# A change to a kernel

A Trainium2 kernel in raw Bass. Each change is traced through the code before it is run; then its result is given, and at the end why.

## The kernel

This version passes the check below. Parts that the changes do not touch are left out, as marked.

~~~python
import concourse.bass as bass
from concourse import mybir
from contextlib import ExitStack
ALU = mybir.AluOpType
ACT = mybir.ActivationFunctionType
AX = mybir.AxisListType
F32 = mybir.dt.float32
F32R = mybir.dt.float32r
BF16 = mybir.dt.bfloat16
U32 = mybir.dt.uint32
I32 = mybir.dt.int32
P = 128
NEG = -1.0e30
def xattn_moe_kernel(nc: bass.Bass, x, ctx, Wi, bi, Wf, bf, ln_scale, Wr, Wg, Wu, Wd, Wsg, Wsu, Wsd, Wse, out):
    B, S, H = x.shape
    NH = Wi.shape[1]
    DH = H // NH
    NE, _, F = Wg.shape
    FS = Wsg.shape[1]
    TOPK = 4
    CAP = 32
    TB = S // P
    NT = B * TB
    KC = H // P
    HC = NH // KC
    GH = 4
    NG = NH // GH
    UB = TB * NG
    NU = B * UB
    HP = 32
    FCH = [(c, min(P, FS - c)) for c in range(0, FS, P)]
    NF = len(FCH)
    EG = P // CAP
    NJ = NE // EG
# ... lines 35 to 41 stand in the diff
        at = [16512]
        def place(name, shape, dt, where=None):
            size = 2 if dt == BF16 else 4
            for n in shape[1:]:
                size *= n
            size = -(-size // 32) * 32
# ... lines 48 to 56 left out
        pick = place("pick", [P, NT, CAP * NE], BF16)
        qn = place("qn", [P, NT, H], F32, pick_at)
        wu_hi_at = at[0]
        wu_hi = place("wu_hi", [P, KC, 2, FS], F32R)
        wu_lo = place("wu_lo", [P, KC, 2, FS], F32R)
        wd_hi = place("wd_hi", [P, NF, H], F32R)
        wd_lo = place("wd_lo", [P, NF, H], F32R)
        wr_raw = place("wr_raw", [P, KC, RC], F32)
        wr_hi = place("wr_hi", [P, KC, RC], F32R)
        wr_lo = place("wr_lo", [P, KC, RC], F32R)
        x2t_hi = place("x2t_hi", [P, 2, KC, S], F32R)
        x2t_lo = place("x2t_lo", [P, 2, KC, S], F32R)
        x2w = place("x2w", [P, 2, TB, XW], F32)
        th = place("th", [P, 2, S], F32)
        s1 = place("s1", [P, 2, S], F32)
        hf = place("hf", [P, 2, S], F32)
        h_hi = place("h_hi", [P, 3, S], F32R)
        h_lo = place("h_lo", [P, 3, S], F32R)
        ident = place("ident", [P, P], F32)
# ... lines 76 to 78 left out
        ident_b = place("ident_b", [P, P], BF16)
        before_b = place("before_b", [P, P], BF16)
        ones_b = place("ones_b", [P, P], BF16)
        slot_no = place("slot_no", [P, CAP], BF16)
        expert_no = place("expert_no", [P, NE], F32)
        row_no = place("row_no", [P, NT, 2], BF16)
# ... lines 85 to 95 left out
        sel = place("sel", [P, TB, NE], F32)
        sel_b = place("sel_b", [P, TB, NE], BF16)
# ... lines 98 to 102 left out
        sofar = place("sofar", [P, NT + 1, NE], BF16)
        vt = place("vt", [P, TB, NE], F32)
        vb = place("vb", [P, TB, NE], BF16)
# ... lines 106 to 115 left out
        ctx_sb = place("ctx_sb", [P, NT, H], F32)
# ... lines 117 to 120 left out
        arg_r = place("arg_r", [51, 2, HC, S], BF16)
        arg_l = place("arg_l", [51, B, S], BF16)
        dd = place("dd", [P, 2, GH, P], F32)
        cc = place("cc", [P, 2, GH, P], F32)
        hT = place("hT", [P, 2, NG, P], F32)
        state = place("state", [P, 2, HC, HP], F32)
        qr = place("qr", [P, 2, P], F32)
        wv = place("wv", [P, 2, HC, HP], F32)
        headsel = place("headsel", [P, B, KC, P], F32)
# ... lines 130 to 132 left out
        causal = place("causal", [P, P], BF16)
# ... lines 134 to 143 left out
        rfac = place("rfac", [P, P], F32)
# ... lines 145 to 156 left out
        NS = len(slots_at)
# ... lines 158 to 160 left out
        NX = 4
# ... lines 162 to 171 left out
        bank = [es.enter_context(nc.psum_tensor(f"bank{n}", [P, 512], F32)) for n in range(8)]
        qk_ps, arg_ps, pv_ps, ht_ps, up_ps, down_ps, misc_ps = bank[0:2], bank[2], bank[3], bank[4], bank[5], bank[6], bank[7]
# ... lines 174 to 178 left out
        argl_in = [sem(f"argl_in{b}") for b in range(B)]
        argr_in = [sem(f"argr_in{c}") for c in range(KC)]
        slot_in = [sem(f"slot_in{n}") for n in range(NS)]
        rows_out = [sem(f"rows_out{b}") for b in range(B)]
        out_done = sem("out_done")
        xe_in = [sem(f"xe_in{n}") for n in range(NX)]
        names = ("dve_chain act_chain pool_chain pads_zero minus_ready vpads_ready ident_ready identb_ready rows_made heads_made selector_ready "
                 "masks_made routing_ready masks_ready ln1_stats ln1_rstd qn_ready "
                 "tposed t_evac gates_ready gates_ln_in gates_e gates_l a_ready fac_ready parts_ready fact_ready wtnm_ready gw_summed "
                 "vaug_ready wv_ready qbd_ready arg_ready d_ready qk_ready c_ready pv_done pv_evac ht_ready norm1 norm_rs "
                 "x_new ln2_stats ln2_rstd x2_ready st_ready state_ready x2t_ready x2hi_ready x2lo_ready logits_ready "
                 "lg_copied nmax_ready ex_ready sel_ready rw_ready excl_ready pick_ready idx_ready idx_added up_ready th_ready "
                 "h_ready hhi_ready hlo_ready downf_done base_ready wshared_ready wr_ready down_all idx_int "
                 "xet_ready xet_evac eup_ready eth_ready eh_ready eht_ready eht_evac edn_ready yhi_ready ylo_ready "
                 "back_ready back_evac comb_done acc_ready final_ready wslot_ready gate_th weight_hi").split()
        s = {n: sem(n) for n in names}
        block = es.enter_context(nc.Block())
        tail = FCH[-1][1]
        weight_parts = [(wr_raw[:, :, :], wr_hi[:, :, :], wr_lo[:, :, :])]
        weight_parts += [(stage_u[:, k, :, :], wu_hi[:, k, :, :], wu_lo[:, k, :, :]) for k in range(KC)]
        weight_parts += [(stage_d[:, 0:NF - 1, :], wd_hi[:, 0:NF - 1, :], wd_lo[:, 0:NF - 1, :]),
                         (stage_d[0:tail, NF - 1, :], wd_hi[0:tail, NF - 1, :], wd_lo[0:tail, NF - 1, :])]
        def unit(n):
            b, u = divmod(n, UB)
            i, g = divmod(u, NG)
            return b, i, g, g // (NG // KC), g % (NG // KC)
        def tok(b, i):
            return slice(b * S + i * P, b * S + (i + 1) * P)
        def tile_at(n, lag):
            for k in range(NT):
# ... lines 209 to 215 stand in the diff
            return bank[0] if n > NU and m % 2 else up_ps
# ... lines 217 to 224 stand in the diff
                sp.dma_start(x_sb[:, TB * b:TB * b + TB, :], x[b].rearrange("(i p) h -> p i h", p=P)).then_inc(x_in[b], 16)
                sp.dma_start(ctx_sb[:, TB * b:TB * b + TB, :], ctx[b].rearrange("(i p) h -> p i h", p=P)).then_inc(ctx_in[b], 16)
            load_batch(0)
            sp.wait_ge(s["pads_zero"], 3)
            with nc.allow_non_contiguous_dma(reason="rows of 16 gates"):
                sp.dma_start(gw[:, :, 0, 0:NH], Wi.rearrange("(k p) g -> p k g", p=P)).then_inc(gw_in, 16)
                sp.dma_start(gw[:, :, 1, 0:NH], Wf.rearrange("(k p) g -> p k g", p=P)).then_inc(gw_in, 16)
                for b in range(1, B):
                    load_batch(b)
                for b in range(B):
                    sp.dma_start(bias[32 * b:32 * b + NH, 0:1], bi.rearrange("(h a) -> h a", a=1)).then_inc(bias_in, 16)
                    sp.dma_start(bias[32 * b:32 * b + NH, 1:2], bf.rearrange("(h a) -> h a", a=1)).then_inc(bias_in, 16)
                sp.dma_start(wr_raw[:, :, 0:NE], Wr.rearrange("(k p) e -> p k e", p=P)).then_inc(wr_in, 16)
                sp.dma_start(wr_raw[:, :, NE:NE + 1], Wse.rearrange("(k p) e -> p k e", p=P)).then_inc(wr_in, 16)
# ... lines 239 to 252 left out
            def load_slot(j):
                n = j % NS
                sp.dma_start(we_up[n][:, :, 0, :, :], Wg[EG * j:EG * j + EG].rearrange("e (p k) f -> p e k f", k=KC)).then_inc(slot_in[n], 16)
                sp.dma_start(we_up[n][:, :, 1, :, :], Wu[EG * j:EG * j + EG].rearrange("e (p k) f -> p e k f", k=KC)).then_inc(slot_in[n], 16)
                sp.dma_start(we_dn[n][0:FK, :, :, :], Wd[EG * j:EG * j + EG].rearrange("e (p k) h -> p e k h", k=2)).then_inc(slot_in[n], 16)
            load_arg_l(0)
            sp.wait_ge(s["parts_ready"], 2)
            for part in range(3):
                sp.dma_start(arg_r[48 + part:49 + part, :, :, :], m_part[0:NH, part, :]).then_inc(argr_in[0], 16)
# ... lines 262 to 265 left out
            sp.wait_ge(s["wshared_ready"], 4)
            load_slot(0)
            for b in range(2, B):
                for c in range(KC):
                    load_arg_r(b, c)
            sp.wait_ge(s["pv_done"], NU)
# ... lines 272 to 278 stand in the diff
            for j in range(NS, NJ):
                sp.wait_ge(s["edn_ready"], j - NS + 1)
                load_slot(j)
            for q in range(4):
                sp.wait_ge(s["final_ready"], q + 1)
                b = (TB * q) // TB
                sp.dma_start(out[b].rearrange("(i p) h -> p i h", p=P), x_sb[:, TB * q:TB * q + TB, :]).then_inc(out_done, 16)
            sp.wait_ge(out_done, 64)
        @block.gpsimd
        def _(pool):
            count = [0]
            def link(ins):
                count[0] += 1
                ins.then_inc(s["pool_chain"], 1)
                pool.wait_ge(s["pool_chain"], count[0])
# ... lines 294 to 322 left out
                pool.tensor_tensor(wv[:, c, :, :], vaug[:, b % 2, 0, HC * c:HC * c + HC, :], w, ALU.mult).then_inc(s["wv_ready"], 1)
# ... lines 324 to 337 left out
                pool.tensor_tensor(lo, raw, hi.bitcast(F32), ALU.subtract).then_inc(s["wr_ready" if m == 0 else "wshared_ready"], 1)
            def gather(j):
                if j == 0:
                    pool.wait_ge(s["idx_int"], 1)
                    for b in range(B):
                        pool.wait_ge(rows_out[b], 16)
                    pool.wait_ge(s["pv_done"], NU)
                    pool.wait_ge(s["ht_ready"], NT)
                    pool.wait_ge(s["norm1"], NT)
                    pool.wait_ge(s["x_new"], NT)
                if j >= NX:
                    pool.wait_ge(s["xet_ready"], j - NX + 1)
                    pool.wait_ge(s["wslot_ready"], j - NX + 1)
                pool.indirect_dma_start(xe[:, j % NX, :], None, rows[:, :], bass.IndirectOffsetOnAxis(ap=idx[:, j:j + 1], axis=0)).then_inc(xe_in[j % NX], 16)
            for n in range(LAST + 1):
                k = (n - 5) // 4
                if n >= 5 and (n - 5) % 4 == 0 and k < NT:
                    pool.wait_ge(s["norm1"], k + 1)
                    pool.tensor_tensor(rs[:, k % 2, :], ssq[:, k % 2, :], mhalf[:, :], ALU.pow).then_inc(s["norm_rs"], 1)
                k = tile_at(n, 6)
                if k is not None:
                    pool.wait_ge(s["ln2_stats"], k + 1)
                    link(pool.tensor_scalar(rstd[:, k:k + 1], mv[:, k, 1:2], 1e-5, None, ALU.add))
                    pool.tensor_tensor(rstd[:, k:k + 1], rstd[:, k:k + 1], mhalf[:, 0:1], ALU.pow).then_inc(s["ln2_rstd"], 1)
                b, u = divmod(n, UB)
                if b + 1 < B and u in (5, 7):
# ... lines 364 to 378 stand in the diff
            count = [0]
            def link(ins):
                count[0] += 1
                ins.then_inc(s["act_chain"], 1)
                act.wait_ge(s["act_chain"], count[0])
            def build_qbd(b, g):
                c, r = divmod(g, NG // KC)
                if b > 0:
                    act.wait_ge(s["qk_ready"], UB * (b - 1) + NG + g + 1)
# ... lines 388 to 390 left out
            def weight_hi(m):
# ... lines 392 to 405 left out
            act.wait_ge(s["t_evac"], 2)
# ... lines 407 to 409 left out
            act.activation(nm[:, :], g1[:, :], ACT.Exp, scale=-1.0).then_inc(s["gates_e"], 1)
# ... lines 411 to 413 left out
            act.wait_ge(s["a_ready"], 1)
            act.activation(wfac[:, :], aa[:, 0:P], ACT.Exp, bias=negA0[:, :]).then_inc(s["fac_ready"], 1)
            act.activation(rfac[:, :], mm_[:, P:S], ACT.Exp, scale=-1.0, bias=mm_[:, P - 1:P]).then_inc(s["fac_ready"], 1)
            act.activation(nm[:, :], nm[:, :], ACT.Exp, scale=-1.0).then_inc(s["fac_ready"], 1)
            act.wait_ge(s["fact_ready"], 1)
            act.activation(wtnm[:, 1:3, :], ht_ps[:, P:3 * P].rearrange("p (a t) -> p a t", a=2), ACT.Copy, bias=1e-6).then_inc(s["wtnm_ready"], 1)
# ... lines 420 to 425 stand in the diff
                    if n >= 2:
                        act.wait_ge(s["c_ready"], n - 1)
                    act.activation(dd[:, n % 2, :, :], arg_ps[:, :].rearrange("p (h t) -> p h t", h=GH), ACT.Exp).then_inc(s["d_ready"], 1)
                if n < len(weight_parts):
                    weight_hi(n)
                b, g = divmod(n - 5, UB)
                if n >= 5 and b + 1 < B and g < NG:
                    build_qbd(b + 1, g)
                if n >= 4 and n % 4 == 0 and n // 4 - 1 < NT:
                    k = n // 4 - 1
                    act.wait_ge(s["pv_done"], 4 * k + 4)
                    if k >= 2:
                        act.wait_ge(s["ht_ready"], k - 1)
                    act.activation(hT[:, k % 2, :, :], pv_ps[:, :].rearrange("p (g t) -> p g t", g=NG), ACT.Copy).then_inc(s["pv_evac"], 1)
                bf_ = ffn_at(n, 1)
                if bf_:
                    b, f = bf_
                    m = NF * b + f
                    w = FCH[f][1]
                    act.wait_ge(s["h_ready"], m + 1)
# ... lines 446 to 451 stand in the diff
                    if b >= 2:
                        act.wait_ge(s["up_ready"], NF * (b - 1))
                        act.wait_ge(s["logits_ready"], b - 1)
                    act.activation(x2t_hi[:, b % 2, :, :], misc_ps[:, :].rearrange("p (c t) -> p c t", c=KC), ACT.Copy).then_inc(s["x2hi_ready"], 1)
                b = after_batch(n, 6, 4)
                if b is not None:
                    act.wait_ge(s["nmax_ready"], b + 1)
# ... lines 459 to 477 stand in the diff
            evacuate_rows(0)
            for j in range(-1, NJ):
                if j + 1 < NJ:
                    act.wait_ge(s["eup_ready"], j + 2)
                    if j >= 0:
                        act.wait_ge(s["eh_ready"], j + 1)
                    act.activation(eth[:, :], eup_ps[:, 0:F], ACT.Tanh, scale=0.5).then_inc(s["eth_ready"], 1)
                    if j + 2 < NJ:
                        evacuate_rows(j + 2)
                    act.wait_ge(s["back_ready"], j + 2)
                    if j >= 1:
                        act.wait_ge(s["comb_done"], j)
                    act.activation(back[:, (j + 1) % 2, :], back_ps[:, :].bitcast(BF16), ACT.Copy).then_inc(s["back_evac"], 1)
# ... lines 491 to 496 left out
        def _(pe):
            pe.wait_ge(s["ident_ready"], 1)
            for n in range(2 * B):
# ... lines 500 to 507 left out
                for c in range(KC):
                    for i in range(TB):
                        last = pe.transpose(bank[n % 4][:, (TB * c + i) * P:(TB * c + i + 1) * P], src[:, TB * b + i, c * P:(c + 1) * P], ident[:, :])
                last.then_inc(s["tposed"], 1)
            pe.wait_ge(s["gw_summed"], 1)
            for b in range(B):
                pe.wait_ge(s["t_evac"], 2 * b + 2)
                for gi in range(2):
                    for k in range(2 * KC):
                        src = qT if k < KC else ctxT
                        last = pe.matmul(misc_ps[32 * b:32 * b + 32, gi * S:(gi + 1) * S], gw[:, k, gi, :], src[:, k % KC, b * S:(b + 1) * S],
# ... lines 519 to 521 left out
            for a, src in enumerate((wfac[:, :], nm[:, 0:P], nm[:, P:S])):
                last = pe.transpose(ht_ps[:, a * P:(a + 1) * P], src, ident[:, :])
# ... lines 524 to 528 left out
            def values(n):
                b, i, g, c, r = unit(n)
                pe.wait_ge(s["c_ready"], n + 1)
                if g == 0 and n > 0:
                    pe.wait_ge(s["pv_evac"], n // 4)
                if g == 0:
                    pe.wait_ge(s["vaug_ready"], b + 1)
                o = pv_ps[:, g * P:(g + 1) * P]
                if i == 1:
                    pe.wait_ge(s["state_ready"], KC * b + c + 1)
                    pe.matmul(o, state[:, c, GH * r:GH * r + GH, :].rearrange("p h e -> p (h e)"), qr[:, c, :], start=True, stop=False, skip_group_check=True)
                for h in range(GH):
                    last = pe.matmul(o[32 * h:32 * h + 32, :], vaug[:, b % 2, i, GH * g + h, :], cc[:, n % 2, h, :],
                                     start=(i == 0), stop=True, skip_group_check=True)
                last.then_inc(s["pv_done"], 1)
            def keys_queries(n):
                b, i, g, c, r = unit(n)
                if i == 0:
                    pe.wait_ge(s["qbd_ready"], NG * b + g + 1)
                if n >= 2:
# ... lines 549 to 664 stand in the diff
                    pe.wait_ge(s["idx_added"], B)
                else:
                    pe.wait_ge(s["xet_evac"], j)
                xv = xe[:, j % NX, 0:H].rearrange("p (m k) -> p k m", k=KC)
                for k in range(KC):
                    last = pe.transpose(misc_ps[:, k * P:(k + 1) * P], xv[:, k, :], ident[:, :])
                last.then_inc(s["xet_ready"], 1)
            def back_T(j):
                if j == 0:
                    pe.wait_ge(s["h_ready"], NF * B)
                else:
                    pe.wait_ge(s["back_evac"], j)
                for t in range(NT):
                    pk = pick[:, t, P * j:P * (j + 1)]
                    last = pe.transpose(back_ps[:, :].bitcast(BF16)[:, t * P:(t + 1) * P], pk, ident_b[:, :])
                last.then_inc(s["back_ready"], 1)
            def expert_up(j):
# ... lines 682 to 687 left out
                for k in range(KC):
                    for e in range(EG):
                        last = pe.matmul(eup_ps[32 * e:32 * e + 32, 0:2 * F], xeT[:, j % 2, k, 32 * e:32 * e + 32], we_up[j % NS][:, e, :, k, :],
                                         start=(k == 0), stop=(k == KC - 1), skip_group_check=True)
                last.then_inc(s["eup_ready"], 1)
            def hidden_T(j):
# ... lines 694 to 696 left out
                for k in range(2):
                    last = pe.transpose(misc_ps[0:FK, (KC + k) * P:(KC + k + 1) * P], ev[:, k, :], ident[:, :])
                last.then_inc(s["eht_ready"], 1)
            def expert_down(j):
# ... lines 701 to 705 left out
                for k in range(2):
                    for e in range(EG):
                        last = pe.matmul(edn_ps[32 * e:32 * e + 32, 0:H], ehT[:, k, 32 * e:32 * e + 32], we_dn[j % NS][0:FK, e, k, :],
                                         start=(k == 0), stop=(k == 1), skip_group_check=True)
                last.then_inc(s["edn_ready"], 1)
            def combine(j, tiles):
                pe.wait_ge(s["back_evac"], j + 1)
                pe.wait_ge(s["ylo_ready"], j + 1)
                if j == 0:
                    pe.wait_ge(s["pv_evac"], NT)
                for t in tiles:
                    for q, ys in enumerate((y_hi, y_lo)):
                        last = pe.matmul(acc_ps[t // 2][:, (t % 2) * H:(t % 2 + 1) * H], back[:, j % 2, t * P:(t + 1) * P], ys[:, j % 2, :],
                                         start=(j == 0 and q == 0 and t % 2 == 0), stop=(j == NJ - 1 and q == 1), skip_group_check=True)
                    if j == NJ - 1 and t % 2 == 1:
# ... lines 721 to 728 stand in the diff
                    expert_up(j + 1)
                    if j + 2 < NJ:
                        rows_T(j + 2)
                    if j >= 0:
                        back_T(j + 1)
                if j >= 0:
# ... lines 735 to 742 left out
        def _(dve):
            count = [0]
            def link(ins):
                count[0] += 1
                ins.then_inc(s["dve_chain"], 1)
                dve.wait_ge(s["dve_chain"], count[0])
# ... lines 749 to 797 left out
            dve.scalar_tensor_tensor(g1[:, :], g2[:, :], -1.0, g2[:, :], ALU.mult, ALU.max).then_inc(s["gates_ln_in"], 1)
# ... lines 799 to 803 left out
            link(dve.tensor_tensor_scan(mm_[:, :], aa[:, :], aa[:, :], -3.0e38, ALU.max, ALU.max))
            for src, parts in ((aa, a_part), (mm_, m_part)):
                link(dve.tensor_copy(parts[:, 0, :], src[:, :]))
                link(dve.tensor_tensor(g1[:, :], src[:, :], parts[:, 0, :], ALU.subtract))
                link(dve.tensor_copy(parts[:, 1, :], g1[:, :]))
                link(dve.tensor_tensor(g2[:, :], g1[:, :], parts[:, 1, :], ALU.subtract))
# ... lines 810 to 815 stand in the diff
            def shared_hidden(n):
                b, f = ffn_at(n, 0)
                m = NF * b + f
                w = FCH[f][1]
                ps = up_bank(n, m)
                dve.wait_ge(s["th_ready"], m + 1)
                link(dve.scalar_tensor_tensor(s1[0:w, m % 2, :], th[0:w, m % 2, :], 1.0, ps[0:w, 0:S], ALU.add, ALU.mult))
                if m >= 2:
# ... lines 824 to 830 stand in the diff
                    dve.wait_ge(s["d_ready"], n + 1)
                    dve.wait_ge(s["qk_ready"], n + 1)
                    if n >= 2:
                        dve.wait_ge(s["pv_done"], n - 1)
                    dve.scalar_tensor_tensor(cc[:, n % 2, :, :].rearrange("p h t -> p (h t)"), qk_ps[n % 2][:, :], float(DH) ** -0.5,
                                             dd[:, n % 2, :, :].rearrange("p h t -> p (h t)"), ALU.mult, ALU.mult).then_inc(s["c_ready"], 1)
                b, u = divmod(n, UB)
                if b < B and u in (3, 4):
                    c = u - 3
                    dve.wait_ge(s["st_ready"], KC * b + c + 1)
                    if b > 0:
                        dve.wait_ge(s["pv_done"], UB * (b - 1) + NG + (NG // KC) * (c + 1))
                    dve.tensor_tensor(state[:, c, :, :].rearrange("p h e -> p (h e)"), up_ps[:, 0:HC * HP], blockmask[:, :, :].rearrange("p h e -> p (h e)"), ALU.mult)
                    dve.tensor_tensor(qr[:, c, :], up_ps[:, HC * HP:HC * HP + P], qT[:, c, tok(b, 1)], ALU.mult).then_inc(s["state_ready"], 1)
# ... lines 845 to 860 left out
                    dve.tensor_scalar(ssq[:, k % 2, :], ssq[:, k % 2, :], 1.0 / DH, 1e-6, ALU.mult, ALU.add).then_inc(s["norm1"], 1)
# ... lines 862 to 879 left out
                    dve.tensor_scalar(x2w[:, b % 2, i, 0:H], x_sb[:, k, :], mv[:, k, 0:1], rstd[:, k:k + 1], ALU.subtract, ALU.mult).then_inc(s["x2_ready"], 1)
# ... lines 881 to 886 left out
                if b is not None:
# ... lines 888 to 894 left out
                    dve.tensor_scalar(nmax[:, :], m8[:, :, 0], -1.0, None, ALU.mult).then_inc(s["nmax_ready"], 1)
                    link(dve.tensor_copy(i8f[:, :, :], i8[:, :, :]))
                b = after_batch(n, 7, 5)
                if b is not None:
                    dve.wait_ge(s["ex_ready"], TB * (b + 1))
                    for i in range(TB):
                        link(dve.scalar_tensor_tensor(ex[:, i, :], ex[:, i, :], 1.0, sel[:, i, :], ALU.mult, ALU.mult, accum_out=ssum[:, i:i + 1]))
                    link(dve.reciprocal(rsum[:, :], ssum[:, :]))
                    for i in range(TB):
                        ins = dve.tensor_scalar(x2w[:, b % 2, i, H:XW], ex[:, i, :], rsum[:, i:i + 1], None, ALU.mult)
# ... lines 905 to 919 stand in the diff
                    if b == B - 1:
                        dve.wait_ge(s["idx_added"], B)
                        dve.tensor_tensor(idx[:, :], idxf[:, :, 0], idxf[:, :, 1], ALU.add).then_inc(s["idx_int"], 1)
                b = after_batch(n, 6, 4)
                if b is not None:
# ... lines 925 to 929 left out
                    for t in range(TB * b, TB * b + TB):
                        ins = dve.tensor_tensor(sofar[:, t + 1, :], sofar[:, t, :], sel[:, t % TB, :], ALU.add)
                        if t % TB < TB - 1:
                            link(ins)
                    ins.then_inc(s["sel_ready"], 1)
# ... lines 935 to 944 stand in the diff
                    for i in range(TB):
                        t = TB * b + i
                        ins = dve.scalar_tensor_tensor(x_sb[:, t, :], down_ps[:, i * H:(i + 1) * H], gate[:, t:t + 1], x_sb[:, t, :], ALU.mult, ALU.add)
                    ins.then_inc(s["base_ready"], 1)
            for j in range(NJ):
                dve.wait_ge(xe_in[j % NX], 16 * (j // NX + 1))
                link(dve.tensor_tensor(w4[:, j, :], xe[:, j % NX, H + EG * j:H + EG * j + EG], own_expert[:, j, :], ALU.mult))
                dve.tensor_reduce(wslot[:, j:j + 1], w4[:, j, :], AX.X, ALU.add).then_inc(s["wslot_ready"], 1)
# ... lines 953 to 956 left out
                dve.scalar_tensor_tensor(eh[:, :], es1[:, :], 0.5, eup_ps[:, F:2 * F], ALU.mult, ALU.mult).then_inc(s["eh_ready"], 1)
# ... lines 958 to 966 left out
                dve.tensor_tensor(xv, acc_ps[q][:, :], xv, ALU.add).then_inc(s["final_ready"], 1)
# ... lines 968 to 988 left out
~~~

## The check

Each version is built for the chip and then run in the instruction-level simulator with its race detector on. The run must end, and the outputs must be finite and agree with the reference within bounds. A version can fail by a data race, a semaphore race, a deadlock, NaN or inf, wrong values, a read of memory that it has not written, or a refusal by the build. The simulator fills memory that was never written with NaN and refuses most reads of bytes that still belong to an earlier tile.

## Change 1, to the kernel above

~~~diff
--- before.py
+++ after.py
@@ -35,7 +35,7 @@
     FK = F // 2
     RC = NE + 2
     XW = H + NE
-    LAST = NU + 12
+    LAST = NU + 13
     assert (B, S, H, NH, NE, F) == (4, 256, 256, 16, 32, 176) and TB == KC == 2 and DH == 16
     rows = nc.dram_tensor("routed_rows", (NT * P, XW), F32, kind="Internal").ap()
     with ExitStack() as es:
@@ -209,7 +209,12 @@
                 if n == 4 * k + lag + (1 if k < TB else 0):
                     return k
             return None
-        up_steps = {(b + 1) * UB + 5 + f + (2 if b == B - 2 and f >= NF // 2 else 0): (b, f) for b in range(B) for f in range(NF)}
+        up_steps, down_steps = {}, {}
+        for b in range(B):
+            for f in range(NF):
+                step = (b + 1) * UB + 5 + f + (1 if b == 0 else 2 if b == B - 2 and f >= NF // 2 else 0)
+                up_steps[step] = (b, f)
+                down_steps[step + (3 if f == NF - 1 or b == B - 1 else 2)] = (b, f)
         def ffn_at(n, lag):
             return up_steps.get(n - lag)
         def up_bank(n, m):
@@ -217,8 +222,12 @@
         def after_batch(n, u, last_u=None):
             if last_u is not None and n - B * UB in (u, last_u):
                 return B - 1 if n - B * UB == last_u else None
-            b = (n - u) // UB - 1
-            return b if (n - u) % UB == 0 and 0 <= b < B else None
+            for b in range(B):
+                if n == (b + 1) * UB + u + (1 if b == 0 else 0):
+                    return b
+            return None
+        def store_rows(engine, b):
+            engine.dma_start(rows[b * S:(b + 1) * S, :].rearrange("(i p) w -> p i w", p=P), x2w[:, b % 2, :, :]).then_inc(rows_out[b], 16)
         @block.sync
         def _(sp):
             def load_batch(b):
@@ -272,7 +281,10 @@
             sp.wait_ge(s["ht_ready"], NT)
             sp.wait_ge(s["norm1"], NT)
             sp.wait_ge(s["x_new"], NT)
-            for j in range(1, 4):
+            load_slot(1)
+            sp.wait_ge(s["rw_ready"], B)
+            store_rows(sp, B - 1)
+            for j in range(2, 4):
                 load_slot(j)
             sp.wait_ge(s["downf_done"], B * NF)
             load_slot(4)
@@ -364,15 +376,13 @@
                     c = (u - 5) // 2
                     weigh_values(b + 1, c)
                 bf_ = ffn_at(n, 1)
-                if bf_:
+                if bf_ and bf_[0] < B - 1:
                     b, f = bf_
                     m = NF * b + f
                     w = FCH[f][1]
                     pool.wait_ge(s["hhi_ready"], m + 1)
                     pool.tensor_tensor(h_lo[0:w, m % 3, :], hf[0:w, m % 2, :], h_hi[0:w, m % 3, :].bitcast(F32), ALU.subtract).then_inc(s["hlo_ready"], 1)
-                if NU + 7 <= n < NU + 7 + NX:
-                    gather(n - NU - 7)
-            for j in range(NX, NJ):
+            for j in range(NJ):
                 gather(j)
         @block.scalar
         def _(act):
@@ -420,6 +430,14 @@
             act.activation(wtnm[:, 0, :], ht_ps[:, 0:P], ACT.Copy).then_inc(s["wtnm_ready"], 1)
             for g in range(2, NG):
                 build_qbd(0, g)
+            def shared_tanh(n):
+                b, f = ffn_at(n, 0)
+                m = NF * b + f
+                w = FCH[f][1]
+                act.wait_ge(s["up_ready"], m + 1)
+                if m >= 2:
+                    act.wait_ge(s["h_ready"], m - 1)
+                act.activation(th[0:w, m % 2, :], up_bank(n, m)[0:w, 0:S], ACT.Tanh, scale=0.5).then_inc(s["th_ready"], 1)
             for n in range(LAST + 1):
                 if n < NU:
                     act.wait_ge(s["arg_ready"], n + 1)
@@ -446,6 +464,8 @@
                     if m >= 3:
                         act.wait_ge(s["downf_done"], m - 2)
                     act.activation(h_hi[0:w, m % 3, :], hf[0:w, m % 2, :], ACT.Copy).then_inc(s["hhi_ready"], 1)
+                if n == NU + 4:
+                    shared_tanh(n)
                 b = after_batch(n, 4)
                 if b is not None:
                     act.wait_ge(s["x2t_ready"], b + 1)
@@ -459,19 +479,12 @@
                     for i in range(TB):
                         act.activation(ex[:, i, :], lg[:, i, 0:NE], ACT.Exp, bias=nmax[:, i:i + 1]).then_inc(s["ex_ready"], 1)
                     act.activation(gate[:, TB * b:TB * b + TB], lg[:, :, NE], ACT.Tanh, scale=0.5).then_inc(s["gate_th"], 1)
-                b = after_batch(n, 8, 5)
-                if b is not None:
+                b = after_batch(n, 8)
+                if b is not None and b < B - 1:
                     act.wait_ge(s["rw_ready"], b + 1)
-                    act.dma_start(rows[b * S:(b + 1) * S, :].rearrange("(i p) w -> p i w", p=P), x2w[:, b % 2, :, :]).then_inc(rows_out[b], 16)
-                bf_ = ffn_at(n, 0)
-                if bf_:
-                    b, f = bf_
-                    m = NF * b + f
-                    w = FCH[f][1]
-                    act.wait_ge(s["up_ready"], m + 1)
-                    if m >= 2:
-                        act.wait_ge(s["h_ready"], m - 1)
-                    act.activation(th[0:w, m % 2, :], up_bank(n, m)[0:w, 0:S], ACT.Tanh, scale=0.5).then_inc(s["th_ready"], 1)
+                    store_rows(act, b)
+                if n != NU + 4 and ffn_at(n, 0):
+                    shared_tanh(n)
             def evacuate_rows(j):
                 act.wait_ge(s["xet_ready"], j + 1)
                 act.activation(xeT[:, j % 2, :, :], misc_ps[:, 0:KC * P].rearrange("p (c t) -> p c t", c=KC), ACT.Copy).then_inc(s["xet_evac"], 1)
@@ -549,116 +562,25 @@
                     pe.wait_ge(s["c_ready"], n - 1)
                 pe.matmul(qk_ps[n % 2][:, :], ctxT[:, c, tok(b, i)], qbd[:, c, GH * r:GH * r + GH, i * P:(i + 1) * P],
                           start=True, stop=True).then_inc(s["qk_ready"], 1)
-            pe.wait_ge(s["t_evac"], 2 * B)
-            keys_queries(0)
-            keys_queries(1)
-            for n in range(LAST + 1):
-                if n < NU:
-                    b, i, g, c, r = unit(n)
-                    if i == 0 and r == 0:
-                        pe.wait_ge(argl_in[b], 16)
-                        if c == 0 or b > 0:
-                            pe.wait_ge(argr_in[c], 48 * (b + (c == 0)))
-                    if n >= 1:
-                        pe.wait_ge(s["d_ready"], n)
-                    pe.matmul(arg_ps[:, :], arg_l[:, b, i * P:(i + 1) * P], arg_r[:, c, GH * r:GH * r + GH, i * P:(i + 1) * P], start=True, stop=False)
-                    pe.matmul(arg_ps[:, :], ident_b[:, :], causal[:, :].unsqueeze(1).broadcast_to([P, GH, P]), start=False, stop=True).then_inc(s["arg_ready"], 1)
-                    if n >= 2:
-                        keys_queries(n)
-                if 1 <= n <= NU:
-                    values(n - 1)
-                if n >= 5 and (n - 5) % 4 == 0 and (n - 5) // 4 < NT:
-                    k = (n - 5) // 4
-                    pe.wait_ge(s["pv_evac"], k + 1)
-                    if k >= 1:
-                        pe.wait_ge(s["norm1"], k)
-                    for g in range(NG):
-                        last = pe.transpose(ht_ps[:, g * P:(g + 1) * P], hT[:, k % 2, g, :], ident[:, :])
-                    last.then_inc(s["ht_ready"], 1)
-                b, u = divmod(n, UB)
-                if b < B and u in (3, 4):
-                    c = u - 3
-                    pe.wait_ge(s["wv_ready"], KC * b + c + 1)
-                    if b == 0 and c == 0:
-                        pe.wait_ge(s["masks_ready"], 1)
-                    if b > 0 or c > 0:
-                        pe.wait_ge(s["state_ready"], KC * b + c)
-                    if b >= 2:
-                        pe.wait_ge(s["h_ready"], NF * (b - 1))
-                    pe.matmul(up_ps[:, 0:HC * HP], ctx_sb[:, TB * b, c * P:(c + 1) * P], wv[:, c, :, :].rearrange("p h e -> p (h e)"), start=True, stop=True)
-                    pe.matmul(up_ps[:, HC * HP:HC * HP + P], headsel[:, b, c, :], rfac[:, :], start=True, stop=True, skip_group_check=True).then_inc(s["st_ready"], 1)
-                b = after_batch(n, 4)
-                if b is not None:
-                    pe.wait_ge(s["x2_ready"], TB * (b + 1))
-                    if b == 0:
-                        pe.wait_ge(s["a_ready"], 1)
-                    else:
-                        pe.wait_ge(s["idx_added"], b)
-                    for c in range(KC):
-                        for i in range(TB):
-                            last = pe.transpose(misc_ps[:, (TB * c + i) * P:(TB * c + i + 1) * P], x2w[:, b % 2, i, c * P:(c + 1) * P], ident[:, :])
-                    last.then_inc(s["x2t_ready"], 1)
-                b = after_batch(n, 5, 4)
-                if b is not None:
+            def shared_up(n):
+                b, f = ffn_at(n, 0)
+                m = NF * b + f
+                f0, w = FCH[f]
+                if m == 0:
+                    pe.wait_ge(s["wshared_ready"], 4)
+                if f == 0:
                     pe.wait_ge(s["x2lo_ready"], b + 1)
-                    if b == 0:
-                        pe.wait_ge(s["wr_ready"], 1)
-                    for i in range(TB):
-                        for k in range(KC):
-                            for m, (xs, ws) in enumerate(((x2t_hi, wr_hi), (x2t_hi, wr_lo), (x2t_lo, wr_hi))):
-                                last = pe.matmul(misc_ps[:, RC * i:RC * i + RC], xs[:, b % 2, k, i * P:(i + 1) * P], ws[:, k, :],
-                                                 start=(k == 0 and m == 0), stop=(k == KC - 1 and m == 2))
-                    last.then_inc(s["logits_ready"], 1)
-                b = after_batch(n, 7, 5)
-                if b is not None:
-                    pe.wait_ge(s["sel_ready"], b + 1)
-                    if b == 0:
-                        pe.wait_ge(s["routing_ready"], 1)
-                    for i in range(TB):
-                        pe.matmul(misc_ps[:, NE * i:NE * i + NE], ones_b[:, :], sofar[:, TB * b + i, :], start=True, stop=False)
-                        last = pe.matmul(misc_ps[:, NE * i:NE * i + NE], before_b[:, :], sel_b[:, i, :], start=False, stop=True)
-                    last.then_inc(s["excl_ready"], 1)
-                b = after_batch(n, 9, 6)
-                if b is not None:
-                    pe.wait_ge(s["pick_ready"], TB * (b + 1))
-                    for j in range(NJ):
-                        for i in range(TB):
-                            pk = pick[:, TB * b + i, P * j:P * (j + 1)]
-                            last = pe.matmul(misc_ps[:, 2 * j:2 * j + 2], pk, row_no[:, TB * b + i, :], start=(i == 0), stop=(i == TB - 1))
-                    last.then_inc(s["idx_ready"], 1)
-                bf_ = ffn_at(n, 2)
-                if bf_:
-                    b, f = bf_
-                    m = NF * b + f
-                    w = FCH[f][1]
-                    pe.wait_ge(s["hlo_ready"], m + 1)
-                    if f == 0 and b > 0:
-                        pe.wait_ge(s["base_ready"], b)
-                    for i in range(TB):
-                        for q, (hs, ws) in enumerate(((h_hi, wd_hi), (h_hi, wd_lo), (h_lo, wd_hi))):
-                            last = pe.matmul(down_ps[:, i * H:(i + 1) * H], hs[0:w, m % 3, i * P:(i + 1) * P], ws[0:w, f, :],
-                                             start=(f == 0 and i == 0 and q == 0), stop=(f == NF - 1 and q == 2), skip_group_check=True)
-                    last.then_inc(s["downf_done"], 1)
-                bf_ = ffn_at(n, 0)
-                if bf_:
-                    b, f = bf_
-                    m = NF * b + f
-                    f0, w = FCH[f]
-                    if m == 0:
-                        pe.wait_ge(s["wshared_ready"], 4)
-                    if f == 0:
-                        pe.wait_ge(s["x2lo_ready"], b + 1)
-                        pe.wait_ge(s["state_ready"], min(KC * (b + 2), KC * B))
-                    if m >= 1 and not (n > NU and (n - 1) in up_steps):
-                        pe.wait_ge(s["h_ready"], m)
-                    elif m >= 2:
-                        pe.wait_ge(s["h_ready"], m - 1)
-                    for gu in range(2):
-                        for k in range(KC):
-                            for q, (ws, xs) in enumerate(((wu_hi, x2t_hi), (wu_hi, x2t_lo), (wu_lo, x2t_hi))):
-                                last = pe.matmul(up_bank(n, m)[0:w, gu * S:(gu + 1) * S], ws[:, k, gu, f0:f0 + w], xs[:, b % 2, k, :],
-                                                 start=(k == 0 and q == 0), stop=(k == KC - 1 and q == 2))
-                    last.then_inc(s["up_ready"], 1)
+                pe.wait_ge(s["state_ready"], sum(k < NU and k % UB in (3, 4) for k in range(n + 1)))
+                if m >= 1 and not (n > NU and (n - 1) in up_steps):
+                    pe.wait_ge(s["h_ready"], m)
+                elif m >= 2:
+                    pe.wait_ge(s["h_ready"], m - 1)
+                for gu in range(2):
+                    for k in range(KC):
+                        for q, (ws, xs) in enumerate(((wu_hi, x2t_hi), (wu_hi, x2t_lo), (wu_lo, x2t_hi))):
+                            last = pe.matmul(up_bank(n, m)[0:w, gu * S:(gu + 1) * S], ws[:, k, gu, f0:f0 + w], xs[:, b % 2, k, :],
+                                             start=(k == 0 and q == 0), stop=(k == KC - 1 and q == 2))
+                last.then_inc(s["up_ready"], 1)
             def rows_T(j):
                 pe.wait_ge(xe_in[j % NX], 16 * (j // NX + 1))
                 if j == 0:
@@ -721,8 +643,103 @@
                         last.then_inc(s["acc_ready"], 1)
                 if j < NJ - 1 and tiles[-1] == NT - 1:
                     last.then_inc(s["comb_done"], 1)
-            back_T(0)
-            rows_T(0)
+            pe.wait_ge(s["t_evac"], 2 * B)
+            keys_queries(0)
+            keys_queries(1)
+            for n in range(LAST + 1):
+                if n < NU:
+                    b, i, g, c, r = unit(n)
+                    if i == 0 and r == 0:
+                        pe.wait_ge(argl_in[b], 16)
+                        if c == 0 or b > 0:
+                            pe.wait_ge(argr_in[c], 48 * (b + (c == 0)))
+                    if n >= 1:
+                        pe.wait_ge(s["d_ready"], n)
+                    pe.matmul(arg_ps[:, :], arg_l[:, b, i * P:(i + 1) * P], arg_r[:, c, GH * r:GH * r + GH, i * P:(i + 1) * P], start=True, stop=False)
+                    pe.matmul(arg_ps[:, :], ident_b[:, :], causal[:, :].unsqueeze(1).broadcast_to([P, GH, P]), start=False, stop=True).then_inc(s["arg_ready"], 1)
+                    if n >= 2:
+                        keys_queries(n)
+                if 1 <= n <= NU:
+                    values(n - 1)
+                if n >= 5 and (n - 5) % 4 == 0 and (n - 5) // 4 < NT:
+                    k = (n - 5) // 4
+                    pe.wait_ge(s["pv_evac"], k + 1)
+                    if k >= 1:
+                        pe.wait_ge(s["norm1"], k)
+                    for g in range(NG):
+                        last = pe.transpose(ht_ps[:, g * P:(g + 1) * P], hT[:, k % 2, g, :], ident[:, :])
+                    last.then_inc(s["ht_ready"], 1)
+                b, u = divmod(n, UB)
+                if b < B and u in (3, 4):
+                    c = u - 3
+                    pe.wait_ge(s["wv_ready"], KC * b + c + 1)
+                    if b == 0 and c == 0:
+                        pe.wait_ge(s["masks_ready"], 1)
+                    if b > 0 or c > 0:
+                        pe.wait_ge(s["state_ready"], KC * b + c)
+                    if any(k < n for k in up_steps):
+                        pe.wait_ge(s["h_ready"], sum(k < n for k in up_steps))
+                    pe.matmul(up_ps[:, 0:HC * HP], ctx_sb[:, TB * b, c * P:(c + 1) * P], wv[:, c, :, :].rearrange("p h e -> p (h e)"), start=True, stop=True)
+                    pe.matmul(up_ps[:, HC * HP:HC * HP + P], headsel[:, b, c, :], rfac[:, :], start=True, stop=True, skip_group_check=True).then_inc(s["st_ready"], 1)
+                if n == NU + 4:
+                    shared_up(n)
+                b = after_batch(n, 4)
+                if b is not None:
+                    pe.wait_ge(s["x2_ready"], TB * (b + 1))
+                    if b == 0:
+                        pe.wait_ge(s["a_ready"], 1)
+                    else:
+                        pe.wait_ge(s["idx_added"], b)
+                    for c in range(KC):
+                        for i in range(TB):
+                            last = pe.transpose(misc_ps[:, (TB * c + i) * P:(TB * c + i + 1) * P], x2w[:, b % 2, i, c * P:(c + 1) * P], ident[:, :])
+                    last.then_inc(s["x2t_ready"], 1)
+                bf_ = down_steps.get(n)
+                if bf_:
+                    b, f = bf_
+                    m = NF * b + f
+                    w = FCH[f][1]
+                    pe.wait_ge(s["hlo_ready"], m + 1)
+                    if f == 0 and b > 0:
+                        pe.wait_ge(s["base_ready"], b)
+                    for i in range(TB):
+                        for q, (hs, ws) in enumerate(((h_hi, wd_hi), (h_hi, wd_lo), (h_lo, wd_hi))):
+                            last = pe.matmul(down_ps[:, i * H:(i + 1) * H], hs[0:w, m % 3, i * P:(i + 1) * P], ws[0:w, f, :],
+                                             start=(f == 0 and i == 0 and q == 0), stop=(f == NF - 1 and q == 2), skip_group_check=True)
+                    last.then_inc(s["downf_done"], 1)
+                b = after_batch(n, 5, 4)
+                if b is not None:
+                    pe.wait_ge(s["x2lo_ready"], b + 1)
+                    if b == 0:
+                        pe.wait_ge(s["wr_ready"], 1)
+                    for i in range(TB):
+                        for k in range(KC):
+                            for m, (xs, ws) in enumerate(((x2t_hi, wr_hi), (x2t_hi, wr_lo), (x2t_lo, wr_hi))):
+                                last = pe.matmul(misc_ps[:, RC * i:RC * i + RC], xs[:, b % 2, k, i * P:(i + 1) * P], ws[:, k, :],
+                                                 start=(k == 0 and m == 0), stop=(k == KC - 1 and m == 2))
+                    last.then_inc(s["logits_ready"], 1)
+                b = after_batch(n, 7)
+                if b is not None:
+                    pe.wait_ge(s["sel_ready"], b + 1)
+                    if b == 0:
+                        pe.wait_ge(s["routing_ready"], 1)
+                    for i in range(TB):
+                        pe.matmul(misc_ps[:, NE * i:NE * i + NE], ones_b[:, :], sofar[:, TB * b + i, :], start=True, stop=False)
+                        last = pe.matmul(misc_ps[:, NE * i:NE * i + NE], before_b[:, :], sel_b[:, i, :], start=False, stop=True)
+                    last.then_inc(s["excl_ready"], 1)
+                b = after_batch(n, 9)
+                if b is not None:
+                    pe.wait_ge(s["pick_ready"], TB * (b + 1))
+                    for j in range(NJ):
+                        for i in range(TB):
+                            pk = pick[:, TB * b + i, P * j:P * (j + 1)]
+                            last = pe.matmul(misc_ps[:, 2 * j:2 * j + 2], pk, row_no[:, TB * b + i, :], start=(i == 0), stop=(i == TB - 1))
+                    last.then_inc(s["idx_ready"], 1)
+                if n != NU + 4 and ffn_at(n, 0):
+                    shared_up(n)
+                if n == LAST - 2:
+                    rows_T(0)
+                    back_T(0)
             first = range(0, 5)
             for j in range(-1, NJ):
                 if j + 1 < NJ:
@@ -810,6 +827,11 @@
                 dve.tensor_copy(parts[:, 2, :], g2[:, :]).then_inc(s["parts_ready"], 1)
             link(dve.tensor_scalar(negA0[:, :], mm_[:, P - 1:P], -1.0, None, ALU.mult))
             dve.tensor_tensor(nm[:, :], cum[:, :], mm_[:, :], ALU.add).then_inc(s["a_ready"], 1)
+            def slots_taken(b):
+                dve.wait_ge(s["excl_ready"], b + 1)
+                link(dve.tensor_scalar(vt[:, :, :].rearrange("p i e -> p (i e)"), misc_ps[:, 0:TB * NE], 64.0, 128.0, ALU.min, ALU.add))
+                link(dve.scalar_tensor_tensor(vb[:, :, :].rearrange("p i e -> p (i e)"), sel[:, :, :].rearrange("p i e -> p (i e)"), -128.0,
+                                              vt[:, :, :].rearrange("p i e -> p (i e)"), ALU.mult, ALU.add))
             def pick_slots(b, i):
                 return dve.tensor_tensor(pick[:, TB * b + i, :].rearrange("p (e c) -> p e c", c=CAP), vb[:, i, :].unsqueeze(2).broadcast_to([P, NE, CAP]),
                                          slot_no[:, :].unsqueeze(1).broadcast_to([P, NE, CAP]), ALU.is_equal)
@@ -824,7 +846,13 @@
                     dve.wait_ge(s["hlo_ready"], m - 1)
                 dve.scalar_tensor_tensor(hf[0:w, m % 2, :], s1[0:w, m % 2, :], 0.5, ps[0:w, S:2 * S], ALU.mult, ALU.mult).then_inc(s["h_ready"], 1)
             for n in range(LAST + 1):
-                hidden_first = NU < n < NU + 4
+                hidden_first = NU < n <= NU + 4
+                bf_ = ffn_at(n, 1)
+                if bf_ and bf_[0] == B - 1:
+                    m = NF * bf_[0] + bf_[1]
+                    w = FCH[bf_[1]][1]
+                    dve.wait_ge(s["hhi_ready"], m + 1)
+                    dve.tensor_tensor(h_lo[0:w, m % 3, :], hf[0:w, m % 2, :], h_hi[0:w, m % 3, :].bitcast(F32), ALU.subtract).then_inc(s["hlo_ready"], 1)
                 if hidden_first and ffn_at(n, 0):
                     shared_hidden(n)
                 if n < NU:
@@ -905,15 +933,11 @@
                     ins.then_inc(s["rw_ready"], 1)
                     dve.wait_ge(s["gate_th"], b + 1)
                     link(dve.tensor_scalar(gate[:, TB * b:TB * b + TB], gate[:, TB * b:TB * b + TB], 0.5, 0.5, ALU.mult, ALU.add))
-                b = after_batch(n, 7, 5)
-                if b is not None:
-                    dve.wait_ge(s["excl_ready"], b + 1)
-                    link(dve.tensor_scalar(vt[:, :, :].rearrange("p i e -> p (i e)"), misc_ps[:, 0:TB * NE], 64.0, 128.0, ALU.min, ALU.add))
-                    link(dve.scalar_tensor_tensor(vb[:, :, :].rearrange("p i e -> p (i e)"), sel[:, :, :].rearrange("p i e -> p (i e)"), -128.0,
-                                                  vt[:, :, :].rearrange("p i e -> p (i e)"), ALU.mult, ALU.add))
-                    for i in range(TB if b == B - 1 else 1):
-                        pick_slots(b, i).then_inc(s["pick_ready"], 1)
-                b = after_batch(n, 10, 6)
+                b = after_batch(n, 7)
+                if b is not None and b < B - 1:
+                    slots_taken(b)
+                    pick_slots(b, 0).then_inc(s["pick_ready"], 1)
+                b = after_batch(n, 10, 9)
                 if b is not None:
                     dve.wait_ge(s["idx_ready"], b + 1)
                     dve.tensor_tensor(idxf[:, :, :].rearrange("p j a -> p (j a)"), misc_ps[:, 0:2 * NJ], idxf[:, :, :].rearrange("p j a -> p (j a)"), ALU.add).then_inc(s["idx_added"], 1)
@@ -935,10 +959,14 @@
                     dve.wait_ge(s["sel_ready"], b + 1)
                 if not hidden_first and ffn_at(n, 0):
                     shared_hidden(n)
-                b = after_batch(n, 7, 5)
+                b = after_batch(n, 7)
                 if b is not None and b < B - 1:
                     pick_slots(b, 1).then_inc(s["pick_ready"], 1)
-                bf_ = ffn_at(n, 2)
+                if n == NU + 6:
+                    slots_taken(B - 1)
+                    for i in range(TB):
+                        pick_slots(B - 1, i).then_inc(s["pick_ready"], 1)
+                bf_ = down_steps.get(n)
                 if bf_ and bf_[1] == NF - 1:
                     b = bf_[0]
                     dve.wait_ge(s["downf_done"], NF * (b + 1))
~~~

### Trace

1. Hunks in order.
- `LAST` goes from 44 to 45.
- `up_steps` is rebuilt and `down_steps` is new.
- `after_batch` delays batch 0 by one step.
- `store_rows` is new. SP stores batch 3 after `load_slot(1)`, once `rw_ready` reaches 4.
- Pool keeps `h_lo` only for b < 3, and all gathers move after its loop.
- ACT gets `shared_tanh`, moved earlier at n = 36. Its store is limited to b < 3.
- PE gets `shared_up`, moved earlier at n = 36. Downs follow `down_steps`, excl and idx move for batch 3, and `rows_T(0)`/`back_T(0)` are issued at n = 43.
- DVE gets `slots_taken`, `h_lo` for b = 3 (incrementing `hlo_ready`), a wider `hidden_first`, and later picks.
- Banks touched: `bank[0]`, `up_ps`, `down_ps`, `misc_ps`, `back_ps`.

2. Step tables. B=4, UB=8, NU=32. FS is not printed, but the old `LAST` of 44 equals 37+(NF-1)+2 with NF=6, so NF=6.
- Up steps: b0 14..19; b1 21..26; b2 29,30,31,34,35,36; b3 37..42.
- Down steps: b0 16..20,22; b1 23..27,29; b2 31,32,33,36,37,39; b3 40..45.

No key repeats, and 45 is the last trip. `shared_up(36)` finds (2,5), m=17.

3. Do state products and shared ups collide on `up_ps` now that step 19 holds both? At n=19 PE issues the state product first, waiting `h_ready` ≥ 5 (steps 14..18). `shared_up(19)` then waits `state_ready` ≥ 5, counted over k = 3,4,11,12,19, so DVE has emptied the bank. At n=20 the next state product waits `h_ready` ≥ 6, which DVE gives at n=19. At n=27 the count is 12. Both directions are held by those two sums.

4. `bank[0]` at n=34 (m=15): 33 is not an up step, so PE waits `h_ready` ≥ 15. DVE gives that at n=31, after its `cc` reads of both qk banks. From 35 on the banks alternate, with `h_ready` ≥ m-1. Closed.

5. Batch 3 routing: can DVE stall at n=38? `slots_taken(3)` waits `excl_ready` ≥ 4, which PE issues at n=39. Before that PE passes `shared_up(38)`, needing `h_ready` 18 (DVE n=36), and down (2,5), needing `hlo_ready` 18. That one comes from Pool at n=37, from `hhi_ready` 18 (ACT n=37), from `h_ready` 18. excl needs `sel_ready` 4 from DVE n=36. No cycle. PE's idx at n=41 needs `pick_ready` 8 from DVE n=38, and DVE at n=41 takes `idx_ready` 4. Down (3,0) at n=40 needs `base_ready` 3, given by DVE at n=39 after down 39.

6. `rows_T(0)` at n=43 precedes downs 44 and 45. It needs gather(0), hence Pool's loop end, `idx_int` (DVE n=41) and all `rows_out`. Pool's loop no longer needs b = 3 hiddens. SP's batch 3 store needs `rw_ready` 4 (DVE n=37), and its wait on 24 downs comes later in its stream. `back_T(0)` needs `h_ready` 24 from DVE n=42. The build of a cycle is not seen. The bank behind `back_ps` is in left-out lines.

7. `store_rows(sp, 3)` waits only `rw_ready`. Is the x2 half of `x2w` ordered before it? That `rw_ready` instruction follows DVE's `ex_ready` wait. ACT's exps follow the logits, and PE issued those after `x2_ready`. The chain reaches the writes.

8. `h_hi`/`h_lo` have three slots. With down lag 3, m at step s has `h_hi` at s+1 waiting `downf_done` ≥ m-2; down(m-3) falls at n=s for batch 3. DVE's `h_lo` waits `hhi_ready` ≥ m+1, so slot reuse is ordered through ACT. The operands are SBUF float32 views starting at partition 0, legal for DVE.

9. Now `hlo_ready` itself has two incrementers: Pool for m=0..17 and DVE for m=18..23. Is Pool's 18th increment ordered before DVE's first? Pool's m=17 follows `pool.wait_ge(s["hhi_ready"], m + 1)`, that is 18. DVE's m=18, at the head of n=38, follows `dve.wait_ge(s["hhi_ready"], m + 1)`, that is 19.

What has DVE seen of Pool by then? `shared_hidden(37)` with m=18 waits `hlo_ready` ≥ m-1 = 17, so Pool's m=16 only. The wait for 18 belongs to `shared_hidden(38)`, which comes after the `h_lo` block at n=38.

10. Does an indirect edge carry Pool's m=17? ACT's `hhi_ready` 19 waits `h_ready` 19 and `downf_done` 16. The 16th down is m=15, and ACT's tanh at 37 needs `up_ready` 19. PE issues that after down m=16, which waited `hlo_ready` 17. `excl_ready` 4 would carry 18, since PE's down (2,5) precedes it, but DVE waits for it only later in n=38. Pool's last `ln2_rstd` is at n=34, earlier in Pool's stream. No printed edge carries increment 18.

11. Consequence. With Pool at 17 and its m=17 subtract unfinished, DVE may raise the count to 18. Then PE's `pe.wait_ge(s["hlo_ready"], m + 1)` for m=17 at n=39 is satisfied by DVE's increment, and PE may read `h_lo[:, 2]` before Pool lands it. DVE's own wait of 18 can pass the same way, letting `hf[:, 1]` be overwritten while Pool reads it. The engines run unsynchronized except through semaphores, as the Trainium skill's architecture overview says, so Pool's usual earliness is no guarantee.

12. Remaining places. `x2t_hi[1]` at n=36 waits `up_ready` 12 and `logits_ready` 2. `misc_ps` passes from idx to `rows_T(0)` through `idx_added` 4. Gathers now run j=0..7 with `xet_ready`/`wslot_ready` gates from j=4. All hold.

13. Weighing. Deadlock and bank conflicts were traced and not found. The fault that stands is `hlo_ready`: increments from two engines with no order between Pool's 18th and DVE's first, while waits of exactly 18 exist on PE and DVE. In likely timing Pool lands first and values would be right, so an ordering detector is what would object. The data races on `h_lo` and `hf` are its consequence and come second. Forecast: a semaphore race on `hlo_ready`.

Verdict before the run: it fails with a semaphore race (chance of passing: 16 in 100).

### Result

The version failed with a semaphore race.

~~~text
SemaphoreRace: DVE (I-3492) increments semaphore 197:hlo_ready from 18 to 19 and is not ordered after PE (I-2105)'s wait for it >= 18, which can be met by Pool (I-446) (incremented it to 18) and also by this update: on hardware the wait may pass after either.
~~~

## Trying a fix

Steps 9 to 11 found this: DVE (I-3492) is the m=18 increment from 18 to 19, PE (I-2105) waits for m=17, and Pool (I-446) supplies 18. DVE must first wait for `hlo_ready` >= m, ordering its increment after Pool's; waiting for PE is unnecessary.

~~~diff
--- before.py
+++ after.py
@@ -852,4 +852,5 @@
                     m = NF * bf_[0] + bf_[1]
                     w = FCH[bf_[1]][1]
+                    dve.wait_ge(s["hlo_ready"], m)
                     dve.wait_ge(s["hhi_ready"], m + 1)
                     dve.tensor_tensor(h_lo[0:w, m % 3, :], hf[0:w, m % 2, :], h_hi[0:w, m % 3, :].bitcast(F32), ALU.subtract).then_inc(s["hlo_ready"], 1)
~~~

At m=18 only Pool's increments can satisfy the new wait, so DVE's increment comes after those counted by PE's wait for 18. Later waits are met by DVE's own earlier increments. Pool's m=17 needs `hhi_ready` 18, fed by DVE's n=36 work, so no cycle appears. The order also covers `h_lo` and `hf`. A second fault hidden in the moved batch 3 steps or in left-out lines remains the main risk. Chance of passing: 85 in 100.

The patched version passed the check.

The pass confirms that ordering DVE's hand-over increment after Pool's 18 cures the race; no chip run was made. "DVE must first wait" is too strong: a counter of DVE's own would also do. The patch gives up letting DVE's m=18 subtract run beside Pool's m=17 one. For m=19..23 the wait adds order that this race does not need, since DVE made the preceding increment itself. No other printed place needs mending.

## Why change 1 failed

The deciding rule is that an increment that a `>=` wait did not count, but that can also meet it in place of one it counted, must be ordered after that wait, or after the increments it counted. The message names the missing order after the wait; the patch passes by giving the other order. Before the change Pool alone raised the counter, so its own order protected these lines.

A chip could be harmed (not run): by the Trainium skill's architecture overview engines synchronize only through semaphores, so PE could read `h_lo[:, 2]` early and `hf[:, 1]` could be overwritten under Pool.

The trace in hindsight. The forecast was right, by the reported cause. Steps 9 and 10 decided it, and both hold on a recount.

Step 8 is loose in "SBUF float32 views": `h_lo` is placed as F32R and written without a bitcast; only `h_hi` is bitcast. Its "down(m-3) falls at n=s for batch 3" holds only from m=20: for m=18 and m=19 that down falls one step earlier, at n=36 and n=37. Nothing turned on either.

Step 6 left `back_ps` to left-out lines. The `h_lo` and `hf` races of step 11 were named as consequences; the run reported only the semaphore race, and in the patched version the same wait orders both. Its pass also supports, in the simulator only, the closings on deadlock and banks.

To carry over. When part of the work behind a counting semaphore moves to another engine, check at the hand-over count that the new engine's first increment is ordered after the old engine's last one, or after every wait for that last value; otherwise those waits can pass on the wrong increment.
